# A change to a kernel

A Trainium2 kernel in Tile for eight cores. Each change is traced through the code before it is run; then its result is given, and at the end why.

## The inputs

From the reference program:

~~~python
kernel_name = 'mk_xattn_ffn_d1_seqx_r2_3bedf5'
~~~

The reference program's inputs, by name, type and shape, before any split over the cores:

~~~text
x: bfloat16 [4, 2048, 512]
ctx_1024: bfloat16 [4, 154, 512]
L0_xattn_Wq: bfloat16 [512, 1024]
L0_xattn_Wkv: bfloat16 [512, 2048]
L0_xattn_Wout: bfloat16 [1024, 512]
L0_xattn_bout: bfloat16 [512]
L0_ffn_w1: bfloat16 [2048, 512]
L0_ffn_b1: bfloat16 [2048]
L0_ffn_w2: bfloat16 [512, 2048]
L0_ffn_b2: bfloat16 [512]
L0_ffn_gamma: bfloat16 [512]
L0_ffn_beta: bfloat16 [512]
~~~

## The kernel

This version passes the check below.

~~~python
import contextlib
import concourse.bass as bass
from concourse import mybir
from concourse.libnrt import PhysicalAddress, get_dma_mask_from_physical, logical_to_physical_core_id
from concourse.masks import make_identity
F32 = mybir.dt.float32
BF = mybir.dt.bfloat16
FP16 = mybir.dt.float16
I16 = mybir.dt.int16
ALU = mybir.AluOpType
ACT = mybir.ActivationFunctionType
AX = mybir.AxisListType
D, HID, CTX, INNER = 512, 2048, 154, 1024
HALF = CTX // 2
EPS = 1e-5
GROUP = 256
KD = D // 128
KH = HID // 128
KI = INNER // 128
RANKS = [list(range(8))]
def phys_of(arm, logical):
    return logical_to_physical_core_id(logical, arm.node_id_4, trn_type="TRN2")
def input_shard_spec():
    b = ("core_a", "core_b")
    c = ("core_a", "core_b", "hbm")
    return {
        "x": (b, None, None),
        "ctx_1024": (b, None, None),
        "L0_ffn_w1": (c, None),
        "L0_ffn_w2": (None, c),
    }
def kernel(tc, ins, outs):
    nc = tc.nc
    x, ctx = ins["x"], ins["ctx_1024"]
    wkv, wout, bout = ins["L0_xattn_Wkv"], ins["L0_xattn_Wout"], ins["L0_xattn_bout"]
    w1, b1, w2, b2 = ins["L0_ffn_w1"], ins["L0_ffn_b1"], ins["L0_ffn_w2"], ins["L0_ffn_b2"]
    gamma, beta = ins["L0_ffn_gamma"], ins["L0_ffn_beta"]
    out = outs[0][:, :, :].rearrange("b (s h) n -> s b h n", h=2)
    with contextlib.ExitStack() as es:
        P = lambda name, bufs=1, **k: es.enter_context(tc.tile_pool(name=name, bufs=bufs, **k))
        const = P("const")
        work = P("work", 2)
        grp = P("grp", 2)
        ps = P("ps", 1, space=bass.MemoryType.PSUM)
        pro_stack = contextlib.ExitStack()
        pro = pro_stack.enter_context(tc.tile_pool(name="pro", bufs=1))
        es.enter_context(tc.manual_schedule(engines={mybir.EngineType.Pool, mybir.EngineType.DVE, mybir.EngineType.PE, mybir.EngineType.Activation}))
        odd = nc.scalar.partition_id() % 2
        mine = lambda ap: ap.rearrange("(l h) n -> l (h n)", h=2)[:, bass.ds(odd * D, D)]
        w1s = pro.tile([128, 2, D], BF, name="w1s")
        nc.sync.dma_start(out=w1s[:], in_=w1[:, :].rearrange("(s p) n -> p s n", p=128))
        w2s = pro.tile([128, KD, 256], BF, name="w2s")
        ca = pro.tile([128, 2, D], BF, name="ca")
        nc.sync.dma_start(out=ca[0:HALF, :, :], in_=ctx[0, :, :].rearrange("(p t) n -> p t n", t=2))
        cs = pro.tile([128, D], BF, name="cs")
        rows = const.tile([1, D], BF, name="rows")
        b1r = const.tile([KH, 128], BF, name="b1r")
        wv = [pro.tile([128, KD, 512], BF, name=f"wv{i}") for i in range(2)]
        wo = [pro.tile([128, 2, D], BF, name=f"wo{i}") for i in range(4)]
        load_v = lambda i, eng: eng.dma_start(out=wv[i][:], in_=wkv[:, INNER + 512 * i : INNER + 512 * (i + 1)].rearrange("(k p) n -> p k n", p=128))
        load_v(0, nc.sync)
        nc.sync.dma_start(out=b1r[:], in_=b1[:].rearrange("(t p) -> t p", p=128))
        load_v(1, nc.sync)
        order = (1, 2, 3, 0)
        xs = {g: const.tile([128, 2, D], BF, name=f"xs{g}") for g in order}
        def load_x(g, eng):
            return eng.dma_start(out=xs[g][:], in_=mine(x[0, g * 512 : (g + 1) * 512, :]).rearrange("(t p) n -> p t n", t=2))
        ident = const.tile([128, 128], BF, name="ident")
        make_identity(nc, ident[:])
        ident32 = const.tile([128, 128], F32, name="ident32")
        nc.gpsimd.tensor_copy(out=ident32[:], in_=ident[:])
        ones = const.tile([128, 128], F32, name="ones")
        nc.vector.memset(ones[:], 1.0)
        ones_bf = const.tile([128, 128], BF, name="ones_bf")
        nc.vector.memset(ones_bf[:], 1.0)
        fill = const.tile([128, D], BF, name="fill")
        nc.vector.memset(fill[:], 0.0)
        nhalf = const.tile([128, 2], F32, name="nhalf")
        nc.vector.memset(nhalf[:], -0.5)
        warm = const.tile([128, 2], F32, name="warm")
        nc.scalar.activation(out=warm[:], in_=nhalf[:], func=ACT.Gelu)
        stat = const.tile([128, 2, 8], F32, name="stat")
        w1q = const.tile([128, 2, 8, D], BF, name="w1q")
        w2q = const.tile([128, 2, 8, D], BF, name="w2q")
        part = const.tile([128, 2], F32, name="part")
        junk = pro.tile([128, 2, D], BF, name="junk")
        mcol = const.tile([128, 2], F32, name="mcol")
        sw = const.tile([128, 2], F32, name="sw")
        w1o = pro.tile([128, 2, KD, 128], BF, name="w1o")
        w2o = pro.tile([128, 2, KD, 128], BF, name="w2o")
        gb = const.tile([128, D], BF, name="gb")
        bb = const.tile([128, D], BF, name="bb")
        b2b = const.tile([128, D], BF, name="b2b")
        b1c = const.tile([128, KH], F32, name="b1c")
        tot = const.tile([128, 2], F32, name="tot")
        wp = [None, None]
        w2c = w2s[:].rearrange("p k (s n) -> p s k n", s=2)
        wn = (w1s[:].rearrange("p s (k n) -> p s k n", k=KD), w2c)
        wo_, wq_ = (w1o, w2o), (w1q, w2q)
        def reach(i):
            nc.scalar.activation(out=junk[:], in_=(w1s, w2s)[i][:].rearrange("p a b -> p (a b)").rearrange("p (a b) -> p a b", a=2), func=ACT.Abs, accum_out=part[:, i : i + 1])
            inc = cc.remote_dma_broadcast_einops(stat[:, i], part[:, i : i + 1], remote_sem=cc.sems[3 * i], repeat="R p f -> S p (R f)")
            cc.wait_inc(cc.sems[3 * i], inc, acquire=[stat[:, i]])
        def warm_up(n):
            for _ in range(n):
                nc.tensor.matmul(idle[:], ones_bf[:], fill[:], start=True, stop=True)
        def turn(i):
            wp[i] = ps.tile([128, 2, KD, 128], BF, name="wp", tag=("z", "o")[i], bufs=(3, 2)[i])
            for s in range(2):
                for k in range(KD):
                    nc.tensor.transpose(wp[i][:, s, k, :], wn[i][:, s, k, :], ident[:])
        def total(i):
            mp = ps.tile([128, 8], F32, name="mp", tag="mi", bufs=1)
            nc.tensor.matmul(mp[:], ones[:], stat[:, i], start=True, stop=True)
            return [
                lambda: nc.vector.tensor_reduce(out=tot[:, i : i + 1], in_=mp[:], axis=AX.X, op=ALU.add),
                lambda: nc.vector.tensor_scalar(out=mcol[:, i : i + 1], in0=tot[:, i : i + 1], scalar1=1.0 / (D * HID), scalar2=EPS, op0=ALU.mult, op1=ALU.max),
                lambda: nc.vector.reciprocal(out=sw[:, i : i + 1], in_=mcol[:, i : i + 1]),
            ]
        def rounded(i, s):
            wi[s] = work.tile([128, KD, 128], I16, name="wi")
            nc.vector.tensor_scalar(out=wi[s][:], in0=wp[i][:, s], scalar1=sw[:, i : i + 1], scalar2=-1.0, op0=ALU.mult, op1=ALU.max)
        def clipped(i, *shards):
            for s in shards:
                nc.vector.tensor_scalar(out=wo_[i][:, s], in0=wi[s][:], scalar1=1.0, scalar2=None, op0=ALU.min)
                inc = cc.remote_dma_broadcast_einops(wq_[i][:, s], wo_[i][:, s].rearrange("p a b -> p (a b)"), remote_sem=cc.sems[1 + 3 * i + s], repeat="R p f -> S p R f")
                waits.append((1 + 3 * i + s, inc, wq_[i][:, s]))
        idle = ps.tile([128, D], F32, name="idle", tag="z", bufs=3)
        waits, wi = [], {}
        weights = contextlib.ExitStack()
        cc = weights.enter_context(tc.collective(replica_groups=RANKS, shared_outs=[stat[:], w1q[:], w2q[:]], sems=6))
        warm_up(6)
        reach(0)
        nc.scalar.copy(out=cs[0:HALF, :], in_=ca[0:HALF, bass.ds(odd, 1), :])
        nc.scalar.dma_start(out=rows[:], in_=bout[None, :])
        x_rows = lambda t: nc.scalar.dma_start(out=xs[order[0]][:, t, :], in_=mine(x[0, order[0] * 512 + t * 256 : order[0] * 512 + (t + 1) * 256, :]))
        for i in range(4):
            if i == 3:
                x_rows(0)
            nc.scalar.dma_start(out=wo[i][:], in_=wout[256 * i : 256 * (i + 1), :].rearrange("(k p) n -> p k n", p=128))
        x_rows(1)
        for v, dst in ((gamma, gb), (beta, bb)):
            nc.scalar.dma_start(out=dst[:], in_=v[None, :].to_broadcast([128, D]))
        nc.scalar.dma_start(out=w2s[:], in_=w2[:, :].rearrange("(o p) n -> p o n", p=128))
        turn(0)
        mt = ps.tile([128, KD], F32, name="mt", tag="o", bufs=2)
        for k in range(KD):
            for t in range(2):
                nc.tensor.matmul(mt[:, k : k + 1], ca[0:HALF, t, k * 128 : (k + 1) * 128], ones_bf[0:HALF, 0:1], start=t == 0, stop=t == 1)
        cm = pro.tile([128, KD], BF, name="cm")
        nc.vector.tensor_scalar(out=cm[:], in0=mt[:], scalar1=1.0 / CTX, scalar2=None, op0=ALU.mult)
        ct = pro.tile([128, KD, HALF], BF, name="ct")
        warm_up(3)
        cp = ps.tile([128, KD, 80], BF, name="cp", tag="tr", bufs=2)
        for k in range(KD):
            nc.tensor.transpose(cp[:, k, 0:HALF], cs[0:HALF, k * 128 : (k + 1) * 128], ident[:HALF, :HALF])
        nc.vector.tensor_copy(out=ct[:], in_=cp[:, :, 0:HALF])
        vt = pro.tile([128, KI, 128], BF, name="vt")
        vm = pro.tile([128, KI], BF, name="vm")
        vmp = ps.tile([128, KI], F32, name="vmp", tag="o", bufs=2)
        cols_of = lambda n, k: wv[n // 4][:, k, (n % 4) * 128 : (n % 4 + 1) * 128]
        def mean_value(i):
            for n in range(4 * i, 4 * i + 4):
                for k in range(KD):
                    nc.tensor.matmul(vmp[:, n : n + 1], cols_of(n, k), cm[:, k : k + 1], start=k == 0, stop=k == KD - 1)
        vp = {}
        def values(i, js=range(4)):
            if js[0] == 0:
                vp[i] = ps.tile([128, 4, HALF], F32, name="vp", tag="tr", bufs=2)
            for j in js:
                for k in range(KD):
                    nc.tensor.matmul(vp[i][:, j, :], cols_of(4 * i + j, k), ct[:, k, :], start=k == 0, stop=k == KD - 1)
            if js[-1] == 3:
                nc.scalar.copy(out=vt[:, 4 * i : 4 * i + 4, 0:HALF], in_=vp[i][:])
        mean_value(0)
        values(0)
        mean_value(1)
        nc.vector.tensor_copy(out=vm[:], in_=vmp[:])
        for f in total(0):
            f()
        for s in range(2):
            rounded(0, s)
            clipped(0, s)
        load_x(order[1], nc.scalar)
        ux = ps.tile([128, D], F32, name="ux", tag="o", bufs=2)
        up = ps.tile([128, D], F32, name="up", tag="z", bufs=3)
        up1 = ps.tile([128, D], F32, name="up1", tag="z", bufs=3)
        x_in = lambda u, t, stop: nc.tensor.matmul(u[:], ident[:], xs[order[0]][:, t, :], start=False, stop=stop)
        for u in (ux, up):
            nc.tensor.matmul(u[:], ones_bf[0:1, :], rows[:], start=True, stop=False)
        for i in range(4):
            if i == 3:
                x_in(ux, 0, False)
            for u in (ux, up):
                for n in range(2 * i, 2 * i + 2):
                    nc.tensor.matmul(u[:], vm[:, n : n + 1].to_broadcast([128, 128]), wo[i][:, n % 2, :], start=False, stop=n == KI - 1)
        values(1)
        b1p = ps.tile([128, KH], BF, name="b1p", tag="mi", bufs=1)
        nc.tensor.transpose(b1p[:], b1r[:], ident[:KH, :KH])
        nc.gpsimd.tensor_copy(out=vt[:, :, HALF:128], in_=vm[:].unsqueeze(2).to_broadcast([128, KI, 128 - HALF]))
        ub = const.tile([128, D], F32, name="ub")
        ub2 = const.tile([128, D], F32, name="ub2")
        us = const.tile([128, D], F32, name="us")
        def special():
            uq = ps.tile([128, D], F32, name="uq", tag="o", bufs=2)
            nc.tensor.matmul(uq[:], ones_bf[0:1, :], rows[:], start=True, stop=False)
            for n in range(KI):
                if n == 3:
                    nc.tensor.matmul(up1[:], ident32[:], ub[:], start=True, stop=False)
                    x_in(up1, 1, True)
                nc.tensor.matmul(uq[:], vt[:, n, :], wo[n // 2][:, n % 2, :], start=False, stop=n == KI - 1)
            return uq
        hq, xb = {}, {}
        def residual(g):
            if g == order[0]:
                nc.gpsimd.tensor_tensor(out=ub2[:], in0=ub[:], in1=b2b[:], op=ALU.add)
            if g == 0:
                nc.gpsimd.tensor_tensor(out=us[:], in0=us[:], in1=b2b[:], op=ALU.add)
            xb[g] = grp.tile([128, 2, D], F32, name="xb", bufs=3)
            for t in range(2):
                nc.gpsimd.tensor_tensor(out=xb[g][:, t, :], in0=xs[g][:, t, :], in1=us[:] if g + t == 0 else ub2[:], op=ALU.add)
        def norm(g, hd_act=False):
            T = range(2)
            first = g == order[0]
            x1 = work.tile([128, 2, D], F32, name="x1")
            st = work.tile([128, 2, 6], F32, name="st")
            mv = work.tile([128, 2, 2], F32, name="mv")
            vv = work.tile([128, 2], F32, name="vv")
            r = work.tile([128, 2], F32, name="r")
            nmr = work.tile([128, 2], F32, name="nmr")
            xh = work.tile([128, 2, D], FP16, name="xh")
            h = work.tile([128, 2, D], FP16, name="y")
            mx = work.tile([128, 2], F32, name="mx")
            inv = work.tile([128, 2], F32, name="inv")
            s = work.tile([128, 2], F32, name="s")
            qi = work.tile([128, 2, D], I16, name="qi")
            hd = work.tile([128, 2, D], BF, name="hd")
            nm = work.tile([128, 1], F32, name="nm")
            cols = [slice(t, t + 1) for t in T]
            def x1_(t):
                nc.gpsimd.tensor_tensor(out=x1[:, t, :], in0=xs[g][:, t, :], in1=us[:] if g + t == 0 else ub[:], op=ALU.add)
            def bn_(*c, done=()):
                for t in c:
                    if t not in done:
                        nc.vector.bn_stats(out=st[:, t, :], in_=x1[:, t, :])
                for t in c:
                    nc.vector.bn_aggr(out=mv[:, t, :], in_=st[:, t, :])
                c = slice(c[0], c[-1] + 1)
                nc.vector.tensor_scalar(out=vv[:, c], in0=mv[:, c, 1], scalar1=1.0 + EPS, scalar2=EPS * EPS, op0=ALU.mult, op1=ALU.add)
                nc.gpsimd.tensor_tensor(out=r[:, c], in0=vv[:, c], in1=nhalf[:, c], op=ALU.pow)
            def nmr_(*c):
                d = slice(c[0], c[-1] + 1)
                nc.vector.scalar_tensor_tensor(out=nmr[:, d], in0=mv[:, d, 0], scalar=-1.0, in1=r[:, d], op0=ALU.mult, op1=ALU.mult)
            def xh_(t):
                if not first and (t == 0 or g != order[2]):
                    return nc.gpsimd.tensor_scalar(out=xh[:, t, :], in0=x1[:, t, :], scalar1=r[:, cols[t]], scalar2=nmr[:, cols[t]], op0=ALU.mult, op1=ALU.add)
                nc.scalar.activation(out=xh[:, t, :], in_=up1[:] if first else x1[:, t, :], func=ACT.Identity, bias=nmr[:, cols[t]], scale=r[:, cols[t]])
            def y_(t):
                (nc.gpsimd if t and g in order[2:] else nc.vector).tensor_tensor(out=h[:, t, :], in0=xh[:, t, :], in1=gb[:], op=ALU.mult)
            def h_(t):
                nc.vector.tensor_tensor(out=h[:, t, :], in0=h[:, t, :], in1=bb[:], op=ALU.add)
            def mx_(t):
                nc.vector.tensor_reduce(out=mx[:, cols[t]], in_=h[:, t, :], axis=AX.X, op=ALU.max, apply_absolute_value=True)
            def inv_(t):
                nc.vector.tensor_scalar(out=inv[:, cols[t]], in0=mx[:, cols[t]], scalar1=EPS, scalar2=1.0 / 127.0, op0=ALU.max, op1=ALU.mult)
            def s_(t):
                nc.vector.reciprocal(out=s[:, cols[t]], in_=inv[:, cols[t]])
            def qi_(t):
                nc.vector.tensor_scalar(out=qi[:, t, :], in0=h[:, t, :], scalar1=s[:, cols[t]], scalar2=127.0, op0=ALU.mult, op1=ALU.min)
            def hd_(t):
                if g == order[1] and t == 0:
                    nc.gpsimd.tensor_scalar(out=hd[:, t, :], in0=qi[:, t, :], scalar1=inv[:, cols[t]], scalar2=1.0, op0=ALU.mult, op1=ALU.mult)
                elif hd_act and t == 0:
                    nc.scalar.activation(out=hd[:, t, :], in_=qi[:, t, :], func=ACT.Copy, scale=inv[:, cols[t]])
                else:
                    nc.vector.tensor_scalar(out=hd[:, t, :], in0=qi[:, t, :], scalar1=inv[:, cols[t]], scalar2=None, op0=ALU.mult)
            if first:
                nc.vector.bn_stats(out=st[:, 0, :], in_=ux[:])
                nc.scalar.copy(out=ub[:], in_=up[:])
                nc.scalar.copy(out=b1c[:], in_=b1p[:])
                bn_(0, done=(0,))
                nc.vector.scalar_tensor_tensor(out=x1[:, 0, :], in0=ux[:], scalar=mv[:, 0, 0:1], in1=gb[:], op0=ALU.subtract, op1=ALU.mult)
                nc.vector.scalar_tensor_tensor(out=h[:, 0, :], in0=x1[:, 0, :], scalar=r[:, 0:1], in1=bb[:], op0=ALU.mult, op1=ALU.add)
                yield
                nc.scalar.activation(out=junk[:, 0, :], in_=up1[:], func=ACT.Identity, accum_out=mv[:, 1, 0:1])
                nc.scalar.activation(out=nm[:], in_=mv[:, 1, 0:1], func=ACT.Copy, scale=-1.0 / D)
                nc.scalar.activation(out=junk[:, 1, :], in_=up1[:], func=ACT.Square, bias=nm[:], accum_out=mv[:, 1, 1:2])
                nc.gpsimd.tensor_scalar(out=vv[:, 1:2], in0=mv[:, 1, 1:2], scalar1=(1.0 + EPS) / D, scalar2=EPS * EPS, op0=ALU.mult, op1=ALU.add)
                nc.gpsimd.tensor_tensor(out=r[:, 1:2], in0=vv[:, 1:2], in1=nhalf[:, 1:2], op=ALU.pow)
                nc.gpsimd.tensor_tensor(out=nmr[:, 1:2], in0=nm[:], in1=r[:, 1:2], op=ALU.mult)
                xh_(1)
                for f in (mx_, inv_, s_, qi_, hd_):
                    f(0)
                yield hd
                for f in (y_, h_, mx_, inv_, s_, qi_, hd_):
                    f(1)
                    if spare:
                        spare.pop(0)()
                yield hd
                return
            if g == order[1]:
                x1_(0)
                yield
                x1_(1)
                yield
                for t in T:
                    nc.vector.bn_stats(out=st[:, t, :], in_=x1[:, t, :])
                    yield
                for t in T:
                    nc.vector.bn_aggr(out=mv[:, t, :], in_=st[:, t, :])
                yield
                nc.vector.tensor_scalar(out=vv[:], in0=mv[:, :, 1], scalar1=1.0 + EPS, scalar2=EPS * EPS, op0=ALU.mult, op1=ALU.add)
                nc.gpsimd.tensor_tensor(out=r[:], in0=vv[:], in1=nhalf[:], op=ALU.pow)
                yield
                nmr_(1)
                xh_(1)
                yield
                nc.vector.scalar_tensor_tensor(out=x1[:, 0, :], in0=x1[:, 0, :], scalar=mv[:, 0, 0:1], in1=gb[:], op0=ALU.subtract, op1=ALU.mult)
                nc.vector.scalar_tensor_tensor(out=h[:, 0, :], in0=x1[:, 0, :], scalar=r[:, 0:1], in1=bb[:], op0=ALU.mult, op1=ALU.add)
                y_(1)
                mx_(0)
                spare.pop(0)()
                h_(1)
                spare.pop(0)()
                inv_(0)
                spare.pop(0)()
                s_(0)
                yield
                mx_(1)
                qi_(0)
                hd_(0)
                for f in (inv_, s_, qi_, hd_):
                    f(1)
                yield hd
                return
            for t in T:
                x1_(t)
            yield
            if g == order[2]:
                nc.vector.bn_stats(out=st[:, 0, :], in_=x1[:, 0, :])
                yield
            bn_(0, 1, done=(0,) if g == order[2] else ())
            yield
            nmr_(0, 1)
            xh_(0)
            yield
            xh_(1)
            yield
            for f, t in ((y_, 1), (y_, 0), (h_, 0), (mx_, 0), (h_, 1), (inv_, 0), (s_, 0), (mx_, 1), (qi_, 0), (hd_, 0), (inv_, 1), (s_, 1), (qi_, 1), (hd_, 1)):
                f(t)
            yield hd
        def to_channels(g, hd, ts=(0, 1), copy=nc.scalar.copy, parts=KD):
            if 0 in ts:
                hq[g] = grp.tile([128, KD, GROUP], BF, name="hq", bufs=2)
            for t in ts:
                tp = ps.tile([128, KD, 128], BF, name="tp", tag="tr", bufs=2)
                for k in range(KD):
                    nc.tensor.transpose(tp[:, k, :], hd[:, t, k * 128 : (k + 1) * 128], ident[:])
                for k in range(0, KD, parts):
                    copy(out=hq[g][:, k : k + parts, t * 128 : (t + 1) * 128], in_=tp[:, k : k + parts, :])
        def chunk(g, z, i, c0=0, c1=GROUP):
            for k in range(KD):
                nc.tensor.matmul(z, w1q[:, i // 8, i % 8, k * 128 : (k + 1) * 128], hq[g][:, k, c0:c1], start=k == 0, stop=k == KD - 1)
        def gelu(G, z, i, c0=0, c1=GROUP):
            j = 2 * (i % 8) + i // 8
            nc.scalar.activation(out=G[:, i, c0:c1], in_=z, func=ACT.Gelu, bias=b1c[:, j : j + 1], scale=mcol[:, 0:1])
        def bank(tag="z"):
            return ps.tile([128, D], F32, name="z", tag=tag, bufs=3 if tag == "z" else 2)
        def layer1(g, hooks, lag=0, pack=0):
            G = grp.tile([128, KH, GROUP], BF, name="G")
            acts = []
            for i in range(KH):
                if i % 2 or i == 0 or i >= pack:
                    z, at = bank(), 0
                chunk(g, z[:, at : at + GROUP], i)
                acts.append((z[:, at : at + GROUP], i))
                at += GROUP
                while len(acts) > (lag if i + 1 < pack else 0):
                    gelu(G, *acts.pop(0))
                hooks.get(i, lambda: None)()
            return G
        def layer1_first(g, hooks):
            G = grp.tile([128, KH, GROUP], BF, name="G")
            lo, hi = slice(0, 128), slice(128, 256)
            z, acts = {}, []
            def emit(lag):
                while len(acts) > lag:
                    gelu(G, *acts.pop(0))
            for cs in ((0,), (1, 2), (3, 4), (5, 6), (7, 8), (9,), (10, 11), (12, 13)):
                zb = bank("tr" if cs[0] == 9 else "z")
                for n, i in enumerate(cs):
                    z[i] = zb[:, n * GROUP : (n + 1) * GROUP]
                    chunk(g, z[i][:, lo], i, 0, 128)
                if cs[0] < 9:
                    for i in cs:
                        gelu(G, z[i][:, lo], i, 0, 128)
                hooks.get(cs[-1], lambda: None)()
            for cs in ((9,), (10, 11), (12, 13), (0, 1, 2), (3, 4, 5), (6, 7, 8)):
                if cs[0] < 9:
                    zb = bank()
                for n, i in enumerate(cs):
                    zi = zb[:, n * 128 : (n + 1) * 128] if i < 9 else z[i][:, hi]
                    chunk(g, zi, i, 128, 256)
                    acts.append((zi, i, 128, 256) if i < 9 else (z[i], i))
                emit(0)
            hooks["last"]()
            zb = bank()
            for n, i in enumerate((14, 15)):
                zi = zb[:, n * GROUP : (n + 1) * GROUP]
                chunk(g, zi, i)
                acts.append((zi, i))
            emit(0)
            return G
        class Quant:
            def __init__(self, G):
                self.G = G
                self.acc = work.tile([128, 4, GROUP], BF, name="acc")
            def absolute(self, dst, c):
                nc.vector.tensor_scalar(out=dst[:].bitcast(I16), in0=self.G[:, c * 4 : c * 4 + 4, :].bitcast(I16), scalar1=0x7FFF, scalar2=None, op0=ALU.bitwise_and)
            def partial(self, part, late=False, order=(0, 1, 2, 3)):
                if part == 0:
                    self.order = order
                    self.absolute(self.acc, order[0])
                    self.ab = [work.tile([128, 4, GROUP], BF, name="ab") for _ in range(2)]
                    for n in range(2):
                        self.absolute(self.ab[n], order[n + 1])
                elif part == 1:
                    self.largest(0)
                else:
                    if late:
                        self.largest(1)
                    self.ab.append(work.tile([128, 4, GROUP], BF, name="ab"))
                    self.absolute(self.ab[2], self.order[3])
                    if not late:
                        self.largest(1)
                    self.largest(2)
            def largest(self, n):
                nc.vector.tensor_tensor(out=self.acc[:], in0=self.acc[:], in1=self.ab[n][:], op=ALU.max)
            def fold(self):
                acc = self.acc
                nc.vector.tensor_tensor(out=acc[:, 0:2, :], in0=acc[:, 0:2, :], in1=acc[:, 2:4, :], op=ALU.max)
                nc.vector.tensor_tensor(out=acc[:, 0, :], in0=acc[:, 0, :], in1=acc[:, 1, :], op=ALU.max)
            def rowmax(self):
                ap_ = ps.tile([128, 2, 128], BF, name="ap_", tag="mi", bufs=1)
                for i in range(2):
                    nc.tensor.transpose(ap_[:, i, :], self.acc[:, 0, i * 128 : (i + 1) * 128], ident[:])
                m2 = work.tile([128, 2], F32, name="m2")
                nc.vector.tensor_reduce(out=m2[:], in_=ap_[:], axis=AX.X, op=ALU.max)
                iv = work.tile([128, 2], F32, name="iv")
                nc.vector.tensor_scalar(out=iv[:], in0=m2[:], scalar1=EPS, scalar2=1.0 / 127.0, op0=ALU.max, op1=ALU.mult)
                self.s2 = work.tile([128, 2], BF, name="s2")
                with nc.allow_low_precision("quant scale, used consistently"):
                    nc.vector.reciprocal(out=self.s2[:], in_=iv[:])
            def scale(self, between=lambda: None, pool=1):
                self.spread()
                self.multiply(0, pool)
                between()
                for c in range(1, 4):
                    self.multiply(c, pool)
            def spread(self):
                sp = ps.tile([128, 2, 128], F32, name="sp", tag="mi", bufs=1)
                for i in range(2):
                    nc.tensor.matmul(sp[:, i, :], self.s2[:, i : i + 1].to_broadcast([128, 128]), ident[:], start=True, stop=True)
                is2 = work.tile([128, 2], F32, name="is2")
                nc.vector.reciprocal(out=is2[:], in_=self.s2[:])
                self.c2 = work.tile([128, 2], F32, name="c2", bufs=4)
                nc.vector.tensor_scalar(out=self.c2[:], in0=is2[:], scalar1=mcol[:, 1:2], scalar2=None, op0=ALU.mult)
                self.sb = work.tile([128, GROUP], BF, name="sb")
                nc.vector.tensor_copy(out=self.sb[:], in_=sp[:].rearrange("p a b -> p (a b)"))
                self.Q = grp.tile([128, KH, GROUP], BF, name="Q")
            def multiply(self, c, pool=1):
                G4 = self.G[:, c * 4 : c * 4 + 4, :]
                nc.vector.tensor_tensor(out=G4.bitcast(I16), in0=G4, in1=self.sb[:].unsqueeze(1).to_broadcast([128, 4, GROUP]), op=ALU.mult)
                if c < 2:
                    (nc.gpsimd if c < pool else nc.vector).tensor_copy(out=self.Q[:, c * 4 : c * 4 + 4, :], in_=G4.bitcast(I16))
            def finish(self, cs=(2, 3), width=4):
                for c in cs:
                    for j in range(c * 4, c * 4 + 4, width):
                        nc.scalar.copy(out=self.Q[:, j : j + width, :], in_=self.G[:, j : j + width, :].bitcast(I16))
        w2f = w2q[:].rearrange("p s r n -> p (s r) n")
        def layer2(g, q, t, hooks={}, c0=0, c1=D):
            o = ps.tile([128, D], F32, name="o", tag="o", bufs=2)
            for j in range(KH):
                nc.tensor.matmul(o[:, c0:c1], q.Q[:, j, t * 128 : (t + 1) * 128], w2f[:, j, c0:c1], start=j == 0, stop=j == KH - 1)
                hooks.get(j, lambda: None)()
            nc.vector.scalar_tensor_tensor(out=ev[:, g, 0, t, c0:c1], in0=o[:, c0:c1], scalar=q.c2[:, t : t + 1], in1=xb[g][:, t, c0:c1], op0=ALU.mult, op1=ALU.add)
        def send(piece, g, t0, t1, c0=0, c1=D):
            flat = lambda a: a.rearrange("p t n -> p (t n)") if t1 - t0 > 1 else a[:, 0]
            recv = cc.sems[piece]
            for arm in tc.SwitchCoreId([mybir.EngineType.Pool, mybir.EngineType.SP], n=256):
                rank = arm.logical % 8
                base = arm.logical - rank
                root = phys_of(arm, base)
                if rank == 0:
                    if piece == 0:
                        cc.wait_entry_barrier(synchronizes=[])
                    total = 0
                    for r in range(1, 8):
                        total += get_dma_mask_from_physical(phys_of(arm, base + r), root).bit_count()
                    cc.wait_inc(recv, total, acquire=[ev[:, g, :, t0:t1, c0:c1]])
                    for t in range(t0, t1):
                        r0 = g * 256 + t * 128
                        for h in range(2):
                            nc.sync.dma_start(out=out[r0 : r0 + 128, :, h, c0:c1], in_=ev[:, g, h::2, t, c0:c1])
                else:
                    pa = PhysicalAddress.from_phys(root)
                    cc.remote_dma(
                        flat(ev[:, g, rank, t0:t1, c0:c1]), flat(ev[:, g, 0, t0:t1, c0:c1]),
                        remote_sem=recv, pid=pa.pnc, routing_id=pa.rid,
                        dma_engine_mask=get_dma_mask_from_physical(phys_of(arm, base + rank), root))
        g0, g1, g2, g3 = order
        n0, n1, n2, n3 = (norm(g, i > 1) for i, g in enumerate(order))
        box, spare = {}, []
        def run(*fs):
            return lambda: [f() for f in fs]
        step = lambda n: lambda: next(n)
        next(n0)
        uq = special()
        reach(1)
        next(n1)
        hd0 = next(n0)
        next(n1)
        for g in order[2:]:
            load_x(g, nc.scalar)
        nc.scalar.dma_start(out=b2b[:], in_=b2[None, :].to_broadcast([128, D]))
        next(n1)
        to_channels(g0, hd0, [0], nc.vector.tensor_copy, 2)
        next(n1)
        turn(1)
        spare.extend([lambda: None, lambda: None, step(n1), step(n1), lambda: None, lambda: None, step(n1)])
        next(n0)
        def arrive(k=None):
            for _ in range(k or len(waits)):
                k, inc, dst = waits.pop(0)
                cc.wait_inc(cc.sems[k], inc, acquire=[dst])
        def second_shard():
            box.update(h=next(n1))
            rounded(1, 0)
            rounded(1, 1)
        arrive(1)
        G = layer1_first(g0, {
            6: lambda: arrive(1),
            11: lambda: to_channels(g0, hd0, [1]),
            13: run(lambda: nc.scalar.copy(out=us[:], in_=uq[:]), lambda: spare.extend(total(1)), step(n1), second_shard),
            "last": run(lambda: to_channels(g1, box["h"], copy=nc.vector.tensor_copy), lambda: clipped(1, 0, 1), arrive)})
        weights.close()
        next(n2)
        residual(g0)
        q0 = Quant(G)
        q0.partial(0)
        q0.partial(1)
        q0.partial(2, True)
        q0.fold()
        next(n2)
        pro_stack.close()
        evp = P("evp")
        ev = evp.tile([128, 4, 8, 2, D], BF, name="ev")
        G = layer1(g1, {8: q0.rowmax, 10: run(lambda: q0.scale(pool=2), step(n2))}, lag=1, pack=8)
        q0.finish(width=2)
        q1 = Quant(G)
        q1.partial(0)
        next(n2)
        next(n2)
        q1.partial(1)
        hd2 = next(n2)
        next(n3)
        residual(g1)
        cc = es.enter_context(tc.collective(replica_groups=RANKS, shared_outs=[ev[:]], sems=9))
        layer2(g0, q0, 0)
        q1.partial(2)
        q1.fold()
        next(n3)
        layer2(g0, q0, 1, {11: lambda: to_channels(g2, hd2)})
        send(0, g0, 0, 2)
        G = layer1(g2, {8: q1.rowmax, 10: lambda: q1.scale(run(step(n3), step(n3)))})
        q1.finish()
        hd3 = next(n3)
        residual(g2)
        q2 = Quant(G)
        q2.partial(0)
        q2.partial(1)
        layer2(g1, q1, 0)
        q2.partial(2)
        q2.fold()
        layer2(g1, q1, 1, {3: lambda: to_channels(g3, hd3)})
        residual(g3)
        send(1, g1, 0, 2)
        G = layer1(g3, {2: q2.rowmax, 5: lambda: q2.scale(pool=2)})
        q2.finish()
        q3 = Quant(G)
        q3.partial(0)
        q3.partial(1)
        q3.partial(2, True)
        q3.fold()
        layer2(g2, q2, 0, {10: q3.rowmax, 14: q3.spread})
        send(2, g2, 0, 1)
        early = [{0: run(*[lambda c=c: q3.multiply(c, 2) for c in range(4)], q3.finish)}]
        piece = 3
        for g, q, t, cuts in ((g2, q2, 1, (0, 256, D)), (g3, q3, 0, (0, 256, D)), (g3, q3, 1, (0, 256, D))):
            for c0, c1 in zip(cuts, cuts[1:]):
                layer2(g, q, t, early.pop(0) if early else {}, c0, c1)
                send(piece, g, t, t + 1, c0, c1)
                piece += 1
~~~

## The check

Each version is built for the chip and then run in the instruction-level simulator with its race detector on. The run must end, and the outputs must be finite and agree with the reference within bounds. A version can fail by a data race, a semaphore race, a deadlock, NaN or inf, wrong values, a read of memory that it has not written, or a refusal by the build. The simulator fills memory that was never written with NaN and refuses most reads of bytes that still belong to an earlier tile. Tile gives a tile its slot at its first write; tiles of one tag take their slots in the order in which the code first writes them, while other ready work may be reordered; a deadlock over slots is found when the kernel is built.

## Change 1, to the kernel above

~~~diff
--- before.py
+++ after.py
@@ -133,12 +133,10 @@
         reach(0)
         nc.scalar.copy(out=cs[0:HALF, :], in_=ca[0:HALF, bass.ds(odd, 1), :])
         nc.scalar.dma_start(out=rows[:], in_=bout[None, :])
-        x_rows = lambda t: nc.scalar.dma_start(out=xs[order[0]][:, t, :], in_=mine(x[0, order[0] * 512 + t * 256 : order[0] * 512 + (t + 1) * 256, :]))
         for i in range(4):
-            if i == 3:
-                x_rows(0)
             nc.scalar.dma_start(out=wo[i][:], in_=wout[256 * i : 256 * (i + 1), :].rearrange("(k p) n -> p k n", p=128))
-        x_rows(1)
+        for t in range(2):
+            nc.scalar.dma_start(out=xs[order[0]][:, t, :], in_=mine(x[0, order[0] * 512 + t * 256 : order[0] * 512 + (t + 1) * 256, :]))
         for v, dst in ((gamma, gb), (beta, bb)):
             nc.scalar.dma_start(out=dst[:], in_=v[None, :].to_broadcast([128, D]))
         nc.scalar.dma_start(out=w2s[:], in_=w2[:, :].rearrange("(o p) n -> p o n", p=128))
@@ -183,22 +181,22 @@
             clipped(0, s)
         load_x(order[1], nc.scalar)
         ux = ps.tile([128, D], F32, name="ux", tag="o", bufs=2)
-        up = ps.tile([128, D], F32, name="up", tag="z", bufs=3)
         up1 = ps.tile([128, D], F32, name="up1", tag="z", bufs=3)
-        x_in = lambda u, t, stop: nc.tensor.matmul(u[:], ident[:], xs[order[0]][:, t, :], start=False, stop=stop)
-        for u in (ux, up):
-            nc.tensor.matmul(u[:], ones_bf[0:1, :], rows[:], start=True, stop=False)
+        x_in = lambda u, t: nc.tensor.matmul(u[:], ident[:], xs[order[0]][:, t, :], start=False, stop=True)
+        nc.tensor.matmul(ux[:], ones_bf[0:1, :], rows[:], start=True, stop=False)
         for i in range(4):
-            if i == 3:
-                x_in(ux, 0, False)
-            for u in (ux, up):
-                for n in range(2 * i, 2 * i + 2):
-                    nc.tensor.matmul(u[:], vm[:, n : n + 1].to_broadcast([128, 128]), wo[i][:, n % 2, :], start=False, stop=n == KI - 1)
-        values(1)
+            for n in range(2 * i, 2 * i + 2):
+                nc.tensor.matmul(ux[:], vm[:, n : n + 1].to_broadcast([128, 128]), wo[i][:, n % 2, :], start=False, stop=False)
+            if i == 1:
+                values(1, (0, 1))
+        x_in(ux, 0)
+        values(1, (2, 3))
         b1p = ps.tile([128, KH], BF, name="b1p", tag="mi", bufs=1)
         nc.tensor.transpose(b1p[:], b1r[:], ident[:KH, :KH])
+        nc.scalar.copy(out=b1c[:], in_=b1p[:])
         nc.gpsimd.tensor_copy(out=vt[:, :, HALF:128], in_=vm[:].unsqueeze(2).to_broadcast([128, KI, 128 - HALF]))
         ub = const.tile([128, D], F32, name="ub")
+        nc.gpsimd.tensor_tensor(out=ub[:], in0=ux[:], in1=xs[order[0]][:, 0, :], op=ALU.subtract)
         ub2 = const.tile([128, D], F32, name="ub2")
         us = const.tile([128, D], F32, name="us")
         def special():
@@ -207,7 +205,7 @@
             for n in range(KI):
                 if n == 3:
                     nc.tensor.matmul(up1[:], ident32[:], ub[:], start=True, stop=False)
-                    x_in(up1, 1, True)
+                    x_in(up1, 1)
                 nc.tensor.matmul(uq[:], vt[:, n, :], wo[n // 2][:, n % 2, :], start=False, stop=n == KI - 1)
             return uq
         hq, xb = {}, {}
@@ -276,8 +274,6 @@
                     nc.vector.tensor_scalar(out=hd[:, t, :], in0=qi[:, t, :], scalar1=inv[:, cols[t]], scalar2=None, op0=ALU.mult)
             if first:
                 nc.vector.bn_stats(out=st[:, 0, :], in_=ux[:])
-                nc.scalar.copy(out=ub[:], in_=up[:])
-                nc.scalar.copy(out=b1c[:], in_=b1p[:])
                 bn_(0, done=(0,))
                 nc.vector.scalar_tensor_tensor(out=x1[:, 0, :], in0=ux[:], scalar=mv[:, 0, 0:1], in1=gb[:], op0=ALU.subtract, op1=ALU.mult)
                 nc.vector.scalar_tensor_tensor(out=h[:, 0, :], in0=x1[:, 0, :], scalar=r[:, 0:1], in1=bb[:], op0=ALU.mult, op1=ALU.add)
@@ -300,7 +296,6 @@
                 return
             if g == order[1]:
                 x1_(0)
-                yield
                 x1_(1)
                 yield
                 for t in T:
@@ -519,7 +514,6 @@
         reach(1)
         next(n1)
         hd0 = next(n0)
-        next(n1)
         for g in order[2:]:
             load_x(g, nc.scalar)
         nc.scalar.dma_start(out=b2b[:], in_=b2[None, :].to_broadcast([128, D]))
~~~

### Trace

1. The hunks in order.
   - Hunk 1 drops the `x_rows` lambda. All four `wo[i]` loads are now issued first on the Activation queue, then the two halves of `xs[order[0]]`, with the same slices as before.
   - Hunk 2 drops the PSUM tile `up` (tag "z", bufs 3). `x_in` loses its `stop` argument. The `ux` group becomes bias, 8 `vm` matmuls, then `x_in`. `values(1)` is split into (0, 1) and (2, 3). The `b1c` copy moves up. `ub` is now written by `nc.gpsimd.tensor_tensor(out=ub[:], in0=ux[:], in1=xs[order[0]][:, 0, :], op=ALU.subtract)`.
   - Hunk 3 calls `x_in(up1, 1)` with the new signature.
   - Hunk 4 removes the two scalar copies from `norm`'s first branch.
   - Hunk 5 removes one `yield` in the `order[1]` branch.
   - Hunk 6 removes one `next(n1)`.

2. Hunk 1: do the same bytes arrive? For t=0 the rows are 512..767 and for t=1 they are 768..1023, since order[0]=1. `mine` pairs the rows into 128 partitions of 2·D columns and picks D of them by `odd`. The expression is the old lambda's, in a loop. `x_rows` had three uses, the definition and two calls, and all are gone. Each destination is `xs[1][:, t, :]`, read later by `x_in` and by the new subtract. This closes on identical slices.

3. Hunk 2, the `ux` group. The bias matmul has `start=True, stop=False`. For i=0, n=0,1; i=1, n=2,3; i=3, n=6,7, all with `stop=False`. Then `x_in(ux, 0)` has `start=False, stop=True`. Between i=1 and i=2, `values(1, (0, 1))` runs, with its own `start=True` matmuls.
   - Could those starts clear the bits of `ux`? `vp[1]` carries tag "tr" and `ux` tag "o"; PSUM tiles are padded to one bank, so the banks differ and the zero region of one does not reach the other.
   - Tag "o" (2 slots) is first written by `mt`, `vmp`, `ux`, then `uq`. `mt` is read by `cm` before `ux` is needed, and `uq` takes the slot of `vmp`, whose last read is the `vm` copy. Nothing here waits on itself.

4. `values(1, (0, 1))`: `js[0] == 0` allocates `vp[1]`, and `js[-1]` is 1, so no copy. `values(1, (2, 3))`: `js[0]` is 2, so no allocation; `js[-1] == 3` runs `nc.scalar.copy` of all four columns. j=0..3 are all written. Tag "tr" has 2 slots: `cp`, `vp[0]`, `vp[1]`; `cp` is released after `ct`. The second call continues in the same tile, where each j is a separate completed group in disjoint columns, 77 columns of fp32 each (4·77·4 = 1232 bytes, inside one bank). This closes.

5. Removing `up` from tag "z": its former writers were `idle`, `wp[0]`, `up`, `up1`; now `idle`, `wp[0]`, `up1`. That is three tiles in three slots, and `up1` no longer waits for a release. The later `z` banks wait for `idle` (last used in `warm_up(3)`), `wp[0]` (read by `rounded(0, s)`) and `up1`. Fewer holders cannot add a slot wait. The only remaining question is who reads `up`: the read was `nc.scalar.copy(out=ub[:], in_=up[:])`, removed in hunk 4. No dangling name.

6. `b1c`: the copy `nc.scalar.copy(out=b1c[:], in_=b1p[:])` now follows the transpose. `b1c` is a const tile [128, KH] F32 declared early, `b1p` a BF PSUM tile of KH=16 columns. ScalarE may read PSUM and convert to fp32. The first reader is `gelu`, later. Tag "mi" with bufs 1: `mp` from `total(0)`, then `b1p`, then `mp` from `total(1)`; the release of `b1p` is now earlier. This closes.

7. The new `ub` writer. Arithmetic first: `ux` holds bias plus values plus x(t=0); subtracting `xs[1][:, 0, :]` gives bias plus values up to fp32 rounding, which is what `up` held. The value intent is sound, and `ident` times bf16 x is exact.
   - Is the operand legal for its engine? The line is `nc.gpsimd.tensor_tensor(... in0=ux[:] ...)`, and `ux = ps.tile([128, D], F32, name="ux", tag="o", bufs=2)` with `ps = P("ps", 1, space=bass.MemoryType.PSUM)`. So GpSimd reads PSUM.
   - The Trainium skill (PSUM page) states that GpSimd can neither read nor write PSUM, and that any GpSimd operation with a PSUM operand fails the back end's verifier with "GPSIMD Instructions cannot access PSUM".

8. Does anything move this instruction off GpSimd? It is issued on `nc.gpsimd`, not `nc.any`, so the engine is fixed. Is there any earlier GpSimd instruction with a PSUM operand in the passing code that would show it is tolerated? `x1_` reads `xs`, `us`, `ub`; `residual` reads `ub`, `b2b`, `us`, `xs`; `xh_` on gpsimd reads `x1`, and takes `up1` only through `nc.scalar.activation`; the `vt` copy reads `vm`, which is SBUF; `multiply` copies `G4` to `Q`, both SBUF. None touches PSUM. Every former PSUM evacuation went through VectorE or ScalarE. The fault does not close.

9. Hunk 3: `up1[:]` gets `ident32` times `ub` with `start=True`, at n == 3 of `special`, and `ub` is written before, in code order. `x_in(up1, 1)` ends that group with `stop=True`. The call agrees with the two-argument lambda. Closes.

10. Hunk 4: the first branch still reads `ux` by `bn_stats` and `scalar_tensor_tensor` on VectorE, legal for PSUM. Two readers of `ux`, GpSimd and VectorE, share a bank, and Tile's bank tracking would order them; this matters only if the GpSimd read were possible.

11. Hunks 5 and 6: count the yields of `n1`. In order after the change: (1) after both `x1_`, (2) and (3) after each `bn_stats`, (4) after `bn_aggr`, (5) after `vv`/`r`, (6) after `nmr_`/`xh_`, (7) after `s_(0)`, (8) `hd`.
   - Calls of `next(n1)`: before `hd0` one, then the one after `hd0` removed, one after the `b2b` load, one after `to_channels`. That is 3 direct calls, then `spare` gives `step(n1)` three times, reaching 6.
   - `n0`'s last part pops seven entries for its seven functions, so all three are spent. Then the hook at 13 extends `spare` with three `total(1)` lambdas and calls `step(n1)`, number 7, in the part that pops three. `second_shard` then takes number 8, which yields `hd`. `box["h"]` is a tile, as required.
   - Before the change it was 9 yields and 4 direct calls, so the balance is kept. Closes.

12. Weighing: the generator counts, PSUM groups, slot orders and renamed reads all close. The single fault is the GpSimd read of `ux` in PSUM. It does not depend on any schedule, and the hardware rule is checked at build, so it is met before anything runs. The forecast is a refusal by the build.

Verdict before the run: the build refuses it (chance of passing: 3 in 100).

### Result

The version was refused by the build.

~~~text
ValueError: I-322 (InstTensorTensor): ins[0], tensor 'ux_287', is in PSUM, which the Pool engine (nc.gpsimd) cannot read or write, and the compiler refuses it. Issue this instruction on nc.vector or nc.scalar, or give it a tensor in SBUF
~~~

## Trying a fix

Step 7 found this fault: I-322 is the `ub` subtract, and its ins[0], `ux_287`, is the PSUM tile `ux` on `nc.gpsimd`. A repair that keeps `ux` in PSUM as the subtract's operand needs a two-tensor engine that reads PSUM; VectorE qualifies, with only `ux` there. No other printed Pool line has a PSUM operand.

~~~diff
--- before.py
+++ after.py
@@ -197,5 +197,5 @@
         nc.gpsimd.tensor_copy(out=vt[:, :, HALF:128], in_=vm[:].unsqueeze(2).to_broadcast([128, KI, 128 - HALF]))
         ub = const.tile([128, D], F32, name="ub")
-        nc.gpsimd.tensor_tensor(out=ub[:], in0=ux[:], in1=xs[order[0]][:, 0, :], op=ALU.subtract)
+        nc.vector.tensor_tensor(out=ub[:], in0=ux[:], in1=xs[order[0]][:, 0, :], op=ALU.subtract)
         ub2 = const.tile([128, D], F32, name="ub2")
         us = const.tile([128, D], F32, name="us")
~~~

VectorE may read `ux` from PSUM, and the second input and `ub` are in SBUF. The subtract now stands before `bn_stats` in VectorE's order; both wait only for the finished `ux` group, so no cycle arises. `special` and `x1_` still read `ub` after its write. The remaining risk is a fault hidden by the refusal, in the slots or the `n1` count, but three "z" tiles fit three slots and eight yields match eight calls. Chance of passing: 92 in 100.

The patched version passed the check.

The run confirms that moving the subtract to `nc.vector` satisfies the check; the patched version was not run on a chip. The patch cures the fault and keeps the removal of `up`. It gives up the subtract on Pool, so `bn_stats` of `ux` now follows it in VectorE's order. The first branch of `norm`, after that `bn_stats`, is another place for it. The slot and yield counts hold, but no run tested those hunks alone.

## Why change 1 failed

The deciding rule is that GpSimd can neither read nor write PSUM; the Trainium skill's PSUM page states it. The refusal does not depend on any schedule.

In the kernel before the change, `ub` was filled by `nc.scalar.copy(out=ub[:], in_=up[:])`, and ScalarE may read PSUM. The change dropped `up` and that copy together.

On a chip. The build refuses this version, so no program exists and nothing reaches a chip.

The trace in hindsight. The forecast was right. Steps 7 and 8 decided it, and both hold. Step 3's list of the `ux` matmuls leaves out i=2 with n=4,5, which also have `stop=False`; the eight that step 1 counts include them, and the conclusion stands. The recounts hold: 8 yields of `n1` against 3 direct calls, 3 from `spare`, one at the hook and one in `second_shard`; 4·77·4 = 1232 bytes for `vp[1]`. The refusal settles the operand only. The patched version passed with the other hunks in place, which agrees with the closings on slots, groups and generators in steps 3 to 6, 9 and 11 but tests none of them alone. No second fault showed.

To carry over. When a change drops a PSUM evacuation copy and lets a later instruction read the accumulator directly, check the engine of that instruction: one on `nc.gpsimd` can have no operand in PSUM, whether read or written.
